# A change to a kernel

A Trainium2 kernel in raw Bass. Each change is traced through the code before it is run; then its result is given, and at the end why.

## The inputs

From the reference program:

~~~python
kernel_name = 'mk_gps_d1_gnn_r8_5b1157'
~~~

The reference program's inputs, by name, type and shape:

~~~text
x: float32 [1250, 768]
src: int32 [40000]
dst: int32 [40000]
edge_type_3: int32 [40000]
L0_gnn_W1: float32 [3, 768, 768]
L0_gnn_q1: float32 [768, 4]
L0_gnn_k1: float32 [768, 4]
L0_gnn_b1: float32 [768]
L0_gnn_W2: float32 [3, 768, 768]
L0_gnn_q2: float32 [768, 1]
L0_gnn_k2: float32 [768, 1]
L0_gnn_b2: float32 [768]
L0_mix_W_qkv: float32 [768, 2304]
L0_mix_b_qkv: float32 [2304]
L0_mix_W_out: float32 [768, 768]
L0_mix_b_out: float32 [768]
L0_ffn_weight_t: int8 [768, 768]
L0_ffn_bias: float32 [768]
~~~

## The kernel

This version passes the check below. Parts that the changes do not touch are left out, as marked.

~~~python
from contextlib import ExitStack
import concourse.bass as bass
from concourse import mybir
F32 = mybir.dt.float32
F16 = mybir.dt.float16
BF16 = mybir.dt.bfloat16
I32 = mybir.dt.int32
I8 = mybir.dt.int8
U16 = mybir.dt.uint16
ALU = mybir.AluOpType
ACT = mybir.ActivationFunctionType
AX = mybir.AxisListType
ds = bass.ds
P = 128
N = 1250
D = 768
E = 40000
R = 3
H = 4
HD = D // H
K6 = D // P
NB = -(-N // P)
NPAD = NB * P
TAIL = N - (NB - 1) * P
WD = 42
WK = WD * R
NW = -(-N // WD)
ND = NW * WD
DB = 3 * WD
NDB = ND // DB
DTAIL = N - (NDB - 1) * DB
ET = 125
NT = E // ET
CW = 384
# ... lines 35 to 37 left out
V2_0 = U2 + 2
EARLY = 5
# ... lines 40 to 45 stand in the diff
WN = 21
NWN = ND // WN
KN = WN * R
QN = NB * KN
QH = QN // 2
NTAB = 64
# ... lines 52 to 60 stand in the diff
MAXG = -(-NT // TG)
AW = P + 2
A_STEP = 4096
MAGIC = 12582912.0
def build(nc, x, src, dst, et, W1, q1, k1, b1, W2, q2, k2, b2, Wqkv, bqkv, Wo, bo, wf, bf, W1t, W2t, out):
    ctx = ExitStack()
    with ctx:
# ... lines 68 to 71 left out
        def keep(name, shape, dt, size):
            n = size
            for s in shape[1:]:
                n *= s
            t = nc.alloc_sbuf_tensor_at(name, shape, dt, offset=used[0])
            used[0] += -(-n // 32) * 32
            return t
        def place(name, shape, dt, offset):
            return nc.alloc_sbuf_tensor_at(name, shape, dt, offset=base + KEEP + -(-offset // 32) * 32)
        ident = keep("ident", [P, P], F32, 4)
        ident16 = keep("ident16", [P, P], F16, 2)
        identb = keep("identb", [P, P], BF16, 2)
# ... lines 84 to 90 stand in the diff
        mv = keep("mv", [P, 2, 2], F32, 4)
        rstd = keep("rstd", [P, 2, 1], F32, 4)
        bq_col = keep("bq_col", [P, K6], F32, 4)
        cst = keep("cst", [P, 4], F32, 4)
# ... lines 95 to 97 left out
        tick = keep("tick", [P, 2], F32, 4)
        ones = keep("ones", [P, P], F32, 4)
        tabrow = keep("tabrow", [1, NTAB], I32, 4)
        wqk_hi = keep("wqk_hi", [P, K6, 2 * R * H], F16, 2)
        wqk_lo = keep("wqk_lo", [P, K6, 2 * R * H], F16, 2)
        wqk2_hi = keep("wqk2_hi", [P, K6, 2 * R], F16, 2)
        wqk2_lo = keep("wqk2_lo", [P, K6, 2 * R], F16, 2)
        codeT = keep("codeT", [P, NTP], F32, 4)
        sloT = keep("sloT", [P, NTP], F32, 4)
        zrow = keep("zrow", [P, QH], F16, 2)
        assert used[0] <= base + KEEP, used
        xt_hi = place("xt_hi", [P, K6, NPAD], F16, 0)
        xt_lo = place("xt_lo", [P, K6, NPAD], F16, 15360)
        wst = [place(f"wst{j}", [P, K6, CW], F32, 30720 + 9216 * j) for j in range(2)]
        w_hi = [place(f"w_hi{j}", [P, K6, CW], F16, 49152 + 4608 * j) for j in range(2)]
        w_lo = [place(f"w_lo{j}", [P, K6, CW], F16, 58368 + 4608 * j) for j in range(2)]
# ... lines 114 to 130 left out
        sel = place("sel", [2 * R * H, H, 2, R, WN], F32, 195840)
        kq = place("kq", [2 * R * H, NPAD], F32, 190720)
# ... lines 133 to 135 left out
        oh_q = place("oh_q", [P, TG, QN], F16, 190720)
        oh_p = place("oh_p", [P, TG, P], F16, 200800)
        cb = [place(f"cb{j}", [P, QN], U16, 185344 + 1280 * j) for j in range(2)]
        cc_ = [place(f"cc{j}", [P, QN], U16, 145408 + 1280 * j) for j in range(2)]
        ev = [place(f"ev{j}", [P, CW], F32, 67584 + 1536 * j) for j in range(2)]
        ev2 = [place(f"ev2_{j}", [P, 2, CW], F16, 67584 + 1536 * j) for j in range(2)]
        hn = [place(f"hn{j}", [P, NDB, CW], F32, 72288 + 15360 * j) for j in range(2)]
        kq2 = place("kq2", [2 * R, NPAD], F32, 82944)
        CT = place("CT", [P, NWN, NB, R, WN], U16, 127008)
        assert 127008 + NWN * QN * 2 <= 202900
# ... lines 146 to 153 stand in the diff
        tmm = place("tmm", [P, 3, 2], F32, 108832)
        tbc = place("tbc", [P, 3, 2, NTAB], F32, 108864)
        srow = place("srow", [NTAB, 2, NT], F32, 110400)
# ... lines 157 to 162 left out
        ltri = place("ltri", [NTAB, NTAB], F32, 118176)
        e_blk = place("e_blk", [P, 3, ET], F32, 118432)
# ... lines 165 to 171 stand in the diff
        mx = place("mx", [32, H, WD], F32, 113376)
        mx2 = place("mx2", [32, H, WD], F32, 114048)
        tq = place("tq", [32, 2, R * H, WD], F32, 114720)
        xrh = [place(f"xrh{j}", [P, R, NB, XH], F32, (72288, 0)[j]) for j in range(2)]
        qbc = [place(f"qbc{j}", [P, 2, ND], F32, 95456 + 10080 * j) for j in range(2)]
        vb = [place(f"vb{j}", [P, ND], F32, 23168 + 5056 * j) for j in range(2)]
# ... lines 178 to 185 left out
        qb2 = [place(f"qb2_{j}", [P, 2, R, GW], F32, 101568 + 6048 * j) for j in range(2)]
        v2 = [place(f"v2_{j}", [P, GW], F32, 113664 + 1024 * j) for j in range(2)]
# ... lines 188 to 211 left out
        ps = ctx.enter_context(nc.psum_tensor("ps", [P, 8, 512], F32))
        ps16 = ps[:, :, :].bitcast(F16)
        psb = ps[:, :, :].bitcast(BF16).rearrange("p b n -> p (b n)")
        def scratch(name, shape, dt):
            return nc.dram_tensor(name, shape, dt, kind="Internal").ap()
# ... lines 217 to 221 left out
        mb_d = scratch("mb_d", (NW, WK, ND), BF16)
# ... lines 223 to 228 left out
        def sub(t, i):
            v = t[:, ds(i, 1)]
            if len(v.shape) == 2:
                return v
            names = "abcd"[:len(v.shape) - 2]
            return v.rearrange(f"p o {' '.join(names)} -> p (o {names[0]}) {' '.join(names[1:])}")
# ... lines 235 to 247 left out
        w_lo_done = sem("w_lo_done")
        g_done = sem("g_done")
        g_free = sem("g_free")
# ... lines 251 to 267 left out
        acc_out = sem("acc_out")
# ... lines 269 to 272 left out
        ev_out = [sem(f"ev_out{j}") for j in range(2)]
        wqk_step = sem("wqk_step")
        kc_done = sem("kc_done")
        kc_free = sem("kc_free")
        kl_done = sem("kl_done")
        kr_done = sem("kr_done")
        kr_out = sem("kr_out")
# ... lines 280 to 288 left out
        sel_done = sem("sel_done")
        kb_mm = sem("kb_mm")
        kb_done = sem("kb_done")
# ... lines 292 to 298 left out
        ct_in = [sem(f"ct_in{j}") for j in range(2)]
        mt_done = sem("mt_done")
        mt_tr = sem("mt_tr")
        mb_done = sem("mb_done")
        mb_out = [sem(f"mb_out{j}") for j in range(2)]
        mk_step = sem("mk_step")
# ... lines 305 to 314 left out
        x_done = sem("x_done")
# ... lines 316 to 354 left out
        def weights_free(eng, c):
            if c < C_Q:
                eng.wait_ge(g_done, NB * (c + 1))
            elif c < C_O:
                eng.wait_ge(q_done, 3 * NRG * (c - C_Q + 1))
# ... lines 360 to 376 stand in the diff
            count = eng.snap((word >> 9) & 127, min_val=1, max_val=MAXG)
            first = eng.snap(word >> 16, min_val=0, max_val=NWN * MAXG)
            return tile0, count, first
# ... lines 380 to 387 left out
        def store_window(sp, w, stage, u):
            sp.wait_ge(ct_ev, w + 2)
            sp.dma_start(ct_d[:, ds(w, 1), :].rearrange("p o n -> p (o n)"), stage[u][:, :]).then_inc(ct_out[u], 16)
# ... lines 391 to 398 stand in the diff
                         ev[j][:, :].rearrange("p (h n) -> p h n", h=2)).then_inc(ev_out[j], 16)
        CH2 = [W2[r, :, c * CW:(c + 1) * CW].rearrange("(k p) n -> p k n", p=P) for r in range(R) for c in range(2)]
        C_Q, C_O, C_X = 4, 6, 8
        C_2 = C_X + 2 * R
        def weights_load(sp, m):
            sp.wait_ge(w_hi_done, C_X + m - 1)
            sp.wait_ge(w_lo_done, C_X + m - 1)
            sp.dma_start(wst[m % 2][:, :, :], CH[C_X + m]).then_inc(w_in[m % 2], 16)
# ... lines 407 to 413 left out
        def store_h(sp, h, parts=(0, 1)):
            for q in parts:
                b0, b1 = PARTS[q]
# ... lines 417 to 442 left out
        def _(sp):
# ... lines 444 to 504 left out
            for i in range(NB):
                for w in block_windows(i):
                    store_window(sp, w, cc_, (w - W_Q) % 2)
# ... lines 508 to 514 stand in the diff
            sp.wait_ge(xb_done, NB + 1)
            sp.wait_ge(ct_out[0], 16 * 36 + 16)
# ... lines 517 to 520 left out
            weights_load(sp, 1)
            for c in range(2):
                with sp.Fori(0, NB // 2) as ii:
                    for j in range(2):
# ... lines 525 to 569 stand in the diff
            for h in range(H):
                if h >= 2:
# ... lines 572 to 591 left out
                sp.dma_start(wst[m][:, :, :], CH2[m]).then_inc(w_in[m], 16)
            for q in range(2):
# ... lines 594 to 600 stand in the diff
                for r in range(R):
                    sp.dma_start(kbc2[u * KN + r * WN:u * KN + (r + 1) * WN, :],
                                 kq2_d[R + r, 0:ND].unsqueeze(0).to_broadcast([WN, ND])).then_inc(k2_in, 16)
            sp.dma_start(qr2[0:NW, :, :], kq2_d[0:R, 0:ND].rearrange("a (w d) -> w a d", d=WD)).then_inc(q2_in, 16)
# ... lines 605 to 656 left out
        def _(pool):
# ... lines 658 to 683 left out
            def w_lo_part(c):
                pool.wait_ge(w_hi_done, c + 1)
                pool.wait_ge(w_lo_done, c)
                if c >= 2:
                    weights_free(pool, c - 2)
                pool.tensor_tensor(w_lo[c % 2][:, :, :], wst[c % 2][:, :, :], w_hi[c % 2][:, :, :], ALU.subtract).then_inc(w_lo_done, 1)
# ... lines 690 to 702 left out
            pool.memset(sel[:, :, :, :, :], 0.0).then_inc(sel_done, 1)
            pool.wait_ge(sel_done, 1)
            for h in range(H):
                for u in range(2):
# ... lines 707 to 714 stand in the diff
                pool.memset(pf[j][:, ND:ND + 4], 0.0).then_inc(one_done, 1)
            pool.wait_ge(mm_done, H * R * NB + 2)
            pool.memset(xt_hi[:, :, ND:NPAD], 0.0)
            pool.memset(xt_lo[:, :, ND:NPAD], 0.0).then_inc(pad_done, 1)
# ... lines 719 to 747 left out
        def _(act):
            def w_hi_part(c):
                act.wait_ge(w_in[c % 2], 16 * (c // 2 + 1))
                if c >= 2:
                    weights_free(act, c - 2)
                act.activation(w_hi[c % 2][:, :, :], wst[c % 2][:, :, :], ACT.Copy).then_inc(w_hi_done, 1)
# ... lines 754 to 809 left out
            for i in range(NB):
                for hf in range(2):
                    act.wait_ge(y_tr, 2 * i + hf + 1)
                    act.activation(yt_hi[:, 3 * hf:3 * hf + 3, i * P:(i + 1) * P], ps[:, 2 + hf, 0:3 * P].rearrange("p (k n) -> p k n", k=3),
                                   ACT.Copy).then_inc(y_hi, 1)
                for w in block_windows(i):
                    late_out(w)
# ... lines 817 to 874 stand in the diff
                    act.wait_ge(hm_step, 2 * h + step // 3 + 1)
                    if h >= 1:
                        act.wait_ge(hf_done, 2 * h)
                    act.activation(he_e[0:DB, b0:b1, :], he_m[0:DB, b0:b1, :], ACT.Relu, scale=-1.0).then_inc(hx_step, 1)
# ... lines 879 to 891 left out
            def pair(i, ss, sums_of=None):
                a, n = i % R * H + i // R, i * NB + 2 * ss
                for j in range(2):
                    act.wait_ge(v_step, n + j + 1)
                    act.activation(tb[j][:, :], qbc[i % 2][:, 1, :], ACT.Exp, bias=sub(kcol_leak, 2 * ss + j)[:, a:a + 1]).then_inc(y_exp, 1)
                if sums_of is not None:
# ... lines 898 to 904 stand in the diff
                    act.wait_ge(qb_in[i % 2], 16 * (i // 2 + 1))
# ... lines 906 to 919 left out
            def ht_hi(hf):
                for k, b in enumerate(BLOCKS):
                    n = hf * NDB + k
                    act.wait_ge(tr_done, 2 * NB + n + 1)
                    act.activation(xt_hi[:, 3 * hf:3 * hf + 3, b * DB:(b + 1) * DB],
                                   ps[:, n % 4, 0:3 * DB].rearrange("p (k n) -> p k n", k=3), ACT.Copy).then_inc(th_done, 1)
            w_hi_part(C_2)
            ht_hi(0)
# ... lines 928 to 938 stand in the diff
                    for j in range(2):
                        n = (2 * R + m) * NB + 2 * ii + j
                        act.wait_ge(ev_out[j], 16 * ((2 * R + m) * NB // 2 + ii) + 16)
                        act.wait_ge(g_done, 6 * NB + n + 1)
                        act.activation(ev2[j][:, 1, :], ps[:, 6 + j, 0:CW], ACT.Copy).then_inc(xr_hi, 1)
# ... lines 944 to 983 left out
        def _(dve):
# ... lines 985 to 1070 left out
            with dve.Fori(0, NB // 2) as ii:
                for j in range(2):
                    row_stats(sub(X, 2 * ii + j), j, 2 * ii + j, mv[:, j, :])
                for j in range(2):
# ... lines 1075 to 1077 left out
                    dve.tensor_scalar(xn[j][:, :], sub(X, i), mv[:, j, 0:1], rstd[:, j, :], ALU.subtract, ALU.mult).then_inc(ln_done, 1)
                for j in range(2):
                    for hf in range(2):
                        lo_half(2 * ii + j, j, hf)
            for i in range(len(PARTS_OF)):
                dve.sem_inc(oh_free[i], 1)
            def one_hots(w, tile0, count, first):
                with dve.Fori(0, count) as jj:
                    n1 = dve.snap(first + jj + 1)
                    t0 = nc.s_assert_within(tile0 + TG * jj, 0, NTP - TG, skip_runtime_bounds_check_because="tile0 + TG * count <= NT + TG - 1 for every window of the table")
                    for i, (u0, u1) in enumerate(PARTS_OF):
                        dve.wait_ge(oh_free[i], n1)
                        for u in range(u0, u1):
                            dve.tensor_scalar(oh_q[0:ET, u, :], pat[0:ET, :], codeT[0:ET, ds(t0 + u, 1)], neg_w[0:ET, ds(w, 1)],
                                              ALU.subtract, ALU.is_equal)
                            last = dve.tensor_scalar(oh_p[0:ET, u, :], iota_l[0:ET, :], sloT[0:ET, ds(t0 + u, 1)], None, ALU.is_equal)
                        last.then_inc(oh_rdy[i], 1)
            def w_lo_part(c):
                dve.wait_ge(w_hi_done, c + 1)
                dve.wait_ge(w_lo_done, c)
                weights_free(dve, c - 2)
                dve.tensor_tensor(w_lo[c % 2][:, :, :], wst[c % 2][:, :, :], w_hi[c % 2][:, :, :], ALU.subtract).then_inc(w_lo_done, 1)
# ... lines 1100 to 1185 left out
            for i in range(NB):
# ... lines 1187 to 1195 left out
                if i >= NB - 2:
                    w_lo_part(C_O + i - (NB - 2))
            dve.wait_ge(wqk_step, 2)
            dve.tensor_tensor(wqk_lo[:, :, :], ps[:, 4, 0:K6 * 2 * R * H].rearrange("p (k n) -> p k n", k=K6), wqk_hi[:, :, :],
# ... lines 1200 to 1210 stand in the diff
                    with dve.Fori(i0, i1) as ii:
                        for j in range(2):
                            i = 2 * ii + j
                            dve.wait_ge(g_done, 4 * NB + c * NB + i + 1)
                            dve.tensor_tensor(sub(X, i)[:, c * CW:(c + 1) * CW], ps[:, 6 + j, 0:CW], sub(X, i)[:, c * CW:(c + 1) * CW],
# ... lines 1216 to 1241 stand in the diff
                dve.wait_ge(q_sem, q_count)
                dve.wait_ge(t_step, t0 + 1)
                qv = qr[0:NW, :, :].rearrange("p (r h) d -> p r h d", r=R)
# ... lines 1245 to 1268 left out
            def head_z(h, q):
                b0, b1 = PARTS[q]
# ... lines 1271 to 1328 left out
            def ht_lo(hf):
                for k, b in enumerate(BLOCKS):
                    n = hf * NDB + k
                    dve.wait_ge(th_done, 2 * NB + n + 1)
                    dve.tensor_tensor(xt_lo[:, 3 * hf:3 * hf + 3, b * DB:(b + 1) * DB],
                                      ps[:, n % 4, 0:3 * DB].rearrange("p (k n) -> p k n", k=3),
                                      xt_hi[:, 3 * hf:3 * hf + 3, b * DB:(b + 1) * DB], ALU.subtract).then_inc(tl_done, 1)
            ht_lo(0)
            for q in range(2):
# ... lines 1338 to 1344 stand in the diff
                    dve.wait_ge(k2_in, 96)
                with dve.Fori(0, NB // 2) as ii:
                    for j in range(2):
                        dve.wait_ge(xr_hi, m * NB + 2 * ii + j + 1)
                        dve.tensor_tensor(ev2[j][:, 0, :], ps[:, 6 + j, 0:CW], ev2[j][:, 1, :], ALU.subtract).then_inc(g_free, 1)
# ... lines 1350 to 1377 left out
            def weights_part(g, r, ss):
                n = U2 + (g * R + r) * NB + 2 * ss
                for j in range(2):
                    s = 2 * ss + j
# ... lines 1382 to 1388 stand in the diff
                    dve.wait_ge(plo_done, n - U2 + j + 1)
                    dve.scalar_tensor_tensor(p2[j][:, :].rearrange("p (w d) -> p w d", d=WN), v2[j][:, :].rearrange("p (w d) -> p w d", d=WN), 2.0,
                                             CT[:, g * GN:(g + 1) * GN, ds(2 * ss + j, 1), r, :].rearrange("p w o d -> p w (o d)"),
# ... lines 1392 to 1439 left out
        def _(pe):
# ... lines 1441 to 1462 left out
            def product(c, t_hi, t_lo, i, bank):
                hi, lo = w_hi[c % 2], w_lo[c % 2]
                for k in range(K6):
                    a_hi, a_lo = t_hi[:, k, ds(i * P, P)], t_lo[:, k, ds(i * P, P)]
                    pe.matmul(ps[:, bank, 0:CW], a_hi, hi[:, k, :], start=(k == 0), stop=False)
                    pe.matmul(ps[:, bank, 0:CW], a_hi, lo[:, k, :], start=False, stop=False)
                    last = pe.matmul(ps[:, bank, 0:CW], a_lo, hi[:, k, :], start=False, stop=(k == K6 - 1))
                return last
# ... lines 1471 to 1577 left out
            def node_columns(hi, lo, n):
                for i in range(NB):
                    o = ps[:, 4, i * n:(i + 1) * n]
                    for k in range(K6):
                        a_hi, a_lo = xt_hi[:, k, i * P:(i + 1) * P], xt_lo[:, k, i * P:(i + 1) * P]
                        pe.matmul(o, a_hi, hi[:, k, :], start=(i == 0 and k == 0), stop=False, skip_group_check=True)
# ... lines 1584 to 1601 stand in the diff
                with pe.Fori(0, NB // 2) as ii:
# ... lines 1603 to 1654 stand in the diff
                out = [ps[:, bank_of(h, b), b % 2 * (HD + 1):(b % 2 + 1) * (HD + 1)] for b in range(NDB)]
                pe.wait_ge(p_done, n + 3)
                for b in range(NDB):
                    if first and h >= 1 and b == PARTS[0][0]:
                        pe.wait_ge(he_done, 2 * h - 1)
                    mm = pe.matmul(out[b], pf[j][:, b * DB:b * DB + P], x, start=(first and b % 2 == 0), stop=False, skip_group_check=True)
# ... lines 1661 to 1672 left out
            for hf in range(2):
                pe.wait_ge(hn_in[hf], 16)
                for i, b in enumerate(BLOCKS):
# ... lines 1676 to 1679 left out
                    for k in range(3):
                        last = pe.transpose(ps[:, n % 4, k * DB:(k + 1) * DB], hn[hf][0:DB, b, k * P:(k + 1) * P], ident[0:DB, 0:DB])
# ... lines 1682 to 1689 stand in the diff
                with pe.Fori(0, NB // 2) as ii:
                    for j in range(2):
                        pe.wait_ge(g_free, 12 * NB + m * NB + 2 * ii + j + 1)
# ... lines 1693 to 1699 stand in the diff
            def unit_products2(g, r, s, j, first):
                rows = x2[r]
                def cols(a, b):
                    return rows[:, ds(s, 1), a:b].rearrange("p o n -> p (o n)")
                for b in range(2):
                    bank = 4 * (g % 2) + 2 * b
                    p_hi, p_lo = ph2[j][:, b * DB:b * DB + P], pl2[j][:, b * DB:b * DB + P]
                    for p, off, n1 in ((p_hi, D, 1), (p_hi, 0, 0), (p_lo, D, 1)):
                        start = first and p is p_hi and n1 == 1
                        pe.matmul(ps[:, bank, 0:CW], p, cols(off, off + CW), start=start, stop=False, skip_group_check=True)
                        mm = pe.matmul(ps[:, bank + 1, 0:CW + n1], p, cols(off + CW, off + D + n1), start=start, stop=False, skip_group_check=True)
# ... lines 1711 to 1731 left out
            def ffn_product(b):
# ... lines 1733 to 1736 left out
                for hf in range(2):
                    for k in range(K6):
                        mm = pe.matmul(ps[0:DB, 4 + 2 * j + hf, 0:CW], fqt[j][:, k, 0:DB], wf16[:, k, hf * CW:(hf + 1) * CW],
# ... lines 1740 to 1755 left out
def kernel(**inputs):
# ... lines 1757 to 1762 left out
    for name in _INS:
# ... lines 1764 to 1768 left out
        args.append(nc.dram_tensor(f"in_{name}", a.shape, _mybir.dt.from_np(a.dtype), kind="ExternalInput").ap())
    for name in ("W1", "W2"):
        a = _np.ascontiguousarray(arrays[f"in_L0_gnn_{name}"].transpose(0, 2, 1))
        arrays[f"in_{name}t"] = a
        args.append(nc.dram_tensor(f"in_{name}t", a.shape, F32, kind="ExternalInput").ap())
# ... lines 1774 to 1777 left out
~~~

## The check

Each version is built for the chip and then run in the instruction-level simulator with its race detector on. The run must end, and the outputs must be finite and agree with the reference within bounds. A version can fail by a data race, a semaphore race, a deadlock, NaN or inf, wrong values, a read of memory that it has not written, or a refusal by the build. The simulator fills memory that was never written with NaN and refuses most reads of bytes that still belong to an earlier tile.

## Change 1, to the kernel above

~~~diff
--- before.py
+++ after.py
@@ -40,6 +40,7 @@
 PARTS = ((4, NDB), (0, 4))
 BLOCKS = [b for b0, b1 in PARTS for b in range(b0, b1)]
 NRG = 4
+ROWS = ((0, 4), (4, 8), (8, NB))
 RG = NPAD // NRG
 BIG = -1e30
 GW = 2 * DB
@@ -52,9 +53,13 @@
 GN = GW // WN
 NG = ND // GW
 M2_0 = 1
-KEEP = 9504
+KEEP = 9984
 WT_TILES = 2 * R * K6
 PW = 25
+PM = 3 * K6
+S0 = 2 * PM
+SW = 32
+S1 = S0 + SW * NW
 TG = 7
 PARTS_OF = ((0, 2), (2, 4), (4, 6), (6, 7))
 NTP = NT + 8
@@ -84,7 +89,7 @@
         pat = keep("pat", [P, QN], U16, 2)
         iota_l = keep("iota_l", [P, P], F16, 2)
         neg_w = keep("neg_w", [P, NWN], F32, 4)
-        kcol = keep("kcol", [P, NB, R * H], F32, 4)
+        kcol = keep("kcol", [P, NB, 2 * R * H], F32, 4)
         kcol_leak = keep("kcol_leak", [P, NB, R * H], F32, 4)
         mkt = keep("mkt", [P, H, NW], F32, 4)
         stat = keep("stat", [P, 2, 2, 6], F32, 4)
@@ -146,8 +151,7 @@
         mt = [place(f"mt{j}", [P, NB, WK], BF16, 70656 + 2528 * j) for j in range(2)]
         mb = [place(f"mb{j}", [P, ND], BF16, 86816 + 2560 * j) for j in range(2)]
         kbc = place("kbc", [P, H, ND], F32, 91936)
-        tt_junk = [place(f"tt_junk{j}", [P, ND], BF16, 112096 + 2528 * j) for j in range(H // 2)]
-        mk4 = [place(f"mk4_{j}", [P, H], F32, 122208 + 32 * j) for j in range(2)]
+        tt_junk = [place(f"tt_junk{j}", [P, ND], BF16, 112096 + 2528 * j) for j in range(H)]
         e_int = place("e_int", [P, 3, 3, ET], I32, 98304)
         e_flt = place("e_flt", [P, 3, 3, ET], F32, 102816)
         e_key = place("e_key", [P, 3, ET], F32, 107328)
@@ -165,7 +169,7 @@
         e_code = place("e_code", [P, 3, ET], F32, 119936)
         e_lo = place("e_lo", [P, 3, ET], F32, 121440)
         patf = place("patf", [P, QN], F32, 122944)
-        qr = place("qr", [32, R * H, WD], F32, 119200)
+        qr = place("qr", [32, R * H, WD], F32, 122240)
         mr = place("mr", [32, H, WK], F32, 107328)
         al = place("al", [32, R, H, WD], F32, 109344)
         al2 = place("al2", [32, R, H, WD], F32, 111360)
@@ -360,17 +364,10 @@
             else:
                 eng.wait_ge(g_done, NB * (c - 1))
         CH = chunks()
-        def w1_segments():
-            out, p = [], 0
-            while p < NW // 2:
-                def chunk(w):
-                    return 2 * w // NB if w < PW else None
-                q = p + 1
-                while q < NW // 2 and q not in (1, NW // 2 - 1) and (chunk(2 * q), chunk(2 * q + 1)) == (chunk(2 * p), chunk(2 * p + 1)):
-                    q += 1
-                out.append((p, q, (chunk(2 * p), chunk(2 * p + 1))))
-                p = q
-            return out
+        def products_of(w):
+            return range((S0 + SW * w) // PM, (S0 + SW * (w + 1)) // PM)
+        def mask_bank(w):
+            return 4 if w % 2 else 1
         def window(eng, w):
             word = eng.value_load(tabrow[0:1, ds(w, 1)], min_val=0, max_val=(NWN * MAXG << 16) + (MAXG << 9) + NT)
             tile0 = eng.snap(word & 511, min_val=0, max_val=NT - 1)
@@ -391,8 +388,6 @@
         def load_windows(sp, w0, w1, which):
             sp.dma_start(CT[:, w0:w1, :, :, :].rearrange("p w a r d -> p (w a r d)"),
                          ct_d[:, w0:w1, :].rearrange("p w n -> p (w n)")).then_inc(ct_in[which], 16)
-        def splittable(p1):
-            return min(2 * R, min(4 * p1, 2 * PW) // NB + 2)
         def store_xr(sp, m, i, j):
             r, h0 = m // 2, m % 2 * 2
             sp.dma_start(xr_d[h0:h0 + 2, r, ds(i, 1), :, :].rearrange("h o p n -> p (o h) n"),
@@ -508,7 +503,7 @@
                 for t in block_tiles(i):
                     if t + 3 < WT_TILES:
                         wq_load(t + 3)
-            sp.wait_ge(kr_out, NRG)
+            sp.wait_ge(kr_out, len(ROWS))
             sp.dma_start(kq_d[:, :], kq[:, :]).then_inc(kq_st, 16)
             weights_load(sp, 0)
             sp.wait_ge(y_lo, 2 * NB)
@@ -525,45 +520,43 @@
                         i = 2 * ii + j
                         sp.wait_ge(g_free, 4 * NB + c * NB + i + 3)
                         sp.dma_start(acc_d[ds(i * P, P), c * CW:(c + 1) * CW], sub(X, i)[:, c * CW:(c + 1) * CW]).then_inc(acc_out, 16)
-            sp.wait_ge(kb_mm, 1)
+            sp.wait_ge(g_done, 6 * NB)
             load_windows(sp, 0, 2, 0)
             sp.dma_start(qr[0:NW, :, :], kq_d[0:R * H, 0:ND].rearrange("a (w d) -> w a d", d=WD)).then_inc(qr_in, 16)
             sp.wait_ge(kb_mm, H)
             load_windows(sp, 50, NWN, 1)
-            loaded = 4
-            for m in range(2, loaded):
-                weights_load(sp, m)
-            for p0, p1, chunk in w1_segments():
-                with sp.Fori(p0, p1) as wi:
-                    for jw in range(2):
-                        w = 2 * wi + jw
-                        sp.wait_ge(mb_done, w + 3)
-                        sp.dma_start(mb_d[ds(w, 1), :, :].rearrange("o p n -> (o p) n"), mb[jw][0:WK, :]).then_inc(mb_out[jw], 16)
-                        if chunk[jw] is not None:
-                            for j in range(2):
-                                sp.wait_ge(g_free, 6 * NB + 2 * w + j + 3)
-                                store_xr(sp, chunk[jw], 2 * w + j - NB * chunk[jw], j)
-                for m in range(loaded, min(2 * R, splittable(p1) + 2)):
-                    weights_load(sp, m)
-                loaded = min(2 * R, splittable(p1) + 2)
-            def last_stores(v0, v1):
-                with sp.Fori(v0, v1) as v:
-                    for j in range(2):
-                        sp.wait_ge(g_free, 6 * NB + 2 * v + j + 3)
-                        store_xr(sp, 2 * R - 1, 2 * v + j - NB * (2 * R - 1), j)
-            last_stores(PW, PW + 2)
+            weights_load(sp, 2)
+            def store_mask(w):
+                sp.wait_ge(mb_done, w + 1)
+                sp.dma_start(mb_d[w, :, :], mb[w % 2][0:WK, :]).then_inc(mb_out[w % 2], 16)
+            def store_product(n):
+                sp.wait_ge(g_free, 6 * NB + n + 3)
+                store_xr(sp, n // NB, n % NB, n % 2)
+            store_mask(0)
+            for n in range(2):
+                store_product(n)
+            for w in range(NW):
+                if w >= 1:
+                    store_mask(w)
+                for n in products_of(w):
+                    store_product(n)
+                if w in (2, 8, 14):
+                    weights_load(sp, 3 + w // 6)
+            for n in range(S1 // PM, S1 // PM + 2):
+                store_product(n)
             for j in range(2):
                 sp.wait_ge(ev_out[j], 16 * PW + 16)
-                sp.wait_ge(mb_out[j], 16 * NW // 2 + 16)
-            sp.wait_ge(mk_step, 5 * NW + 10)
-            sp.wait_ge(mt_tr, NW + 2)
+                sp.wait_ge(mb_out[j], 16 * NW // 2)
+            sp.wait_ge(mk_step, H * NW)
+            sp.wait_ge(mt_tr, NW)
             load_head(sp, 0)
             sp.wait_ge(t_step, 14)
             sp.dma_start(tq_d.rearrange("s a (w d) -> w (s a) d", d=WD), tq[0:NW, :, :, :].rearrange("w s a d -> w (s a) d")).then_inc(tq_st, 16)
-            last_stores(PW + 2, PW + 3)
+            store_product(S1 // PM + 2)
             sp.wait_ge(tq_st, 16)
             load_table(sp, 0)
-            last_stores(PW + 3, PW + NB // 2)
+            for n in range(S1 // PM + 3, 2 * R * NB):
+                store_product(n)
             for j in range(2):
                 sp.wait_ge(ev_out[j], 16 * (PW + NB // 2) + 16)
             sp.dma_start(b1_bc[:, :], b1.unsqueeze(0).to_broadcast([P, D])).then_inc(b1_in, 16)
@@ -594,7 +587,7 @@
                 store_h(sp, H - 1, (q,))
                 sp.wait_ge(h_st, 16 * (2 * H - 1 + q))
                 load_h(sp, 1, *PARTS[q], 1 + q)
-            sp.wait_ge(kr_out, 2 * NRG)
+            sp.wait_ge(kr_out, 2 * len(ROWS))
             sp.dma_start(kq2_d[:, :], kq2[:, :]).then_inc(kq2_st, 16)
             sp.wait_ge(kq2_st, 16)
             for u in range(2):
@@ -707,8 +700,6 @@
                     last = pool.affine_select(out=sel[:, h, u, :, :], in_=sel[:, h, u, :, :], compare_op=ALU.not_equal, fill=1.0, base=-(R * H + h),
                                               pattern=[[-H, R], [0, WN]], channel_multiplier=1)
             last.then_inc(sel_done, 1)
-            for m in range(2, 2 * R):
-                w_lo_part(C_X + m)
             pool.wait_ge(g_done, 12 * NB)
             for j in range(2):
                 pool.memset(xrh[j][:, :, :, HD:HD + 1].rearrange("p r b o -> p (r b) o"), 1.0)
@@ -817,58 +808,62 @@
             act.wait_ge(wt_used, WT_TILES)
             act.activation(wqk_hi[:, :, :], ps[:, 4, 0:K6 * 2 * R * H].rearrange("p (k n) -> p k n", k=K6), ACT.Copy).then_inc(wqk_step, 1)
             act.activation(wqk2_hi[:, :, :], ps[:, 5, 0:K6 * 2 * R].rearrange("p (k n) -> p k n", k=K6), ACT.Copy).then_inc(wqk_step, 1)
-            for g in range(NRG):
+            for g, (b0, b1) in enumerate(ROWS):
                 act.wait_ge(kr_done, g + 1)
-                act.activation(kq[:, g * RG:(g + 1) * RG], ps[0:2 * R * H, g, 0:RG], ACT.Copy).then_inc(kr_out, 1)
+                act.activation(kq[:, b0 * P:b1 * P], ps[0:2 * R * H, g, 0:(b1 - b0) * P], ACT.Copy).then_inc(kr_out, 1)
             act.wait_ge(kc_free, 1)
-            act.activation(kcol_leak[:, :, :], kcol[:, :, :], ACT.Copy, scale=0.2).then_inc(kl_done, 1)
+            act.activation(kcol_leak[:, :, :], kcol[:, :, R * H:2 * R * H], ACT.Copy, scale=0.2).then_inc(kl_done, 1)
             act.sem_inc(ev_out[0], 16)
             act.sem_inc(ev_out[1], 16)
-            act.sem_inc(mb_out[0], 16)
-            act.sem_inc(mb_out[1], 16)
-            act.sem_inc(mb_done, 2)
-            act.sem_inc(mt_tr, 2)
             w_hi_part(C_X)
+            def node_values(n):
+                h = H - 1 - n
+                b = 3 - 3 * (n % 2)
+                act.wait_ge(kb_mm, n + 1)
+                act.activation(kbc[0:WK, h, :].rearrange("p (q n) -> p q n", q=3), ps[0:WK, b:b + 3, 0:ND // 3], ACT.Copy).then_inc(kb_done, 1)
+            act.wait_ge(g_done, 6 * NB)
+            node_values(0)
+            node_values(1)
+            act.wait_ge(acc_out, 16 * 2 * NB)
+            act.wait_ge(ct_in[0], 16 * 4)
+            def xr_part(n):
+                act.wait_ge(ev_out[n % 2], 16 * (n // 2) + 16)
+                act.wait_ge(g_done, 6 * NB + n + 1)
+                act.activation(ev[n % 2][:, :], ps[:, 6 + n % 2, 0:CW], ACT.Copy).then_inc(g_free, 1)
+                if n % NB == NB - 1 and n // NB + 2 < 2 * R:
+                    w_hi_part(C_X + n // NB + 2)
+            def mask(w):
+                if w >= 2:
+                    act.wait_ge(mt_tr, w - 1)
+                act.activation(mt[w % 2][:, :, :].rearrange("p a (u k) -> p u a k", u=2),
+                               CT[:, 2 * w:2 * w + 2, :, :, :].rearrange("p u a r d -> p u a (r d)"),
+                               ACT.Relu, bias=cst[:, 3:4], scale=BIG).then_inc(mt_done, 1)
+            def mask_out(w):
+                o = 1024 * mask_bank(w)
+                act.wait_ge(mt_tr, w + 1)
+                if w >= 2:
+                    act.wait_ge(mk_step, H * (w - 1))
+                    act.wait_ge(mb_out[w % 2], 16 * (w // 2))
+                act.activation(mb[w % 2][0:WK, :], psb[0:WK, o:o + ND], ACT.Copy).then_inc(mb_done, 1)
+            mask(0)
+            node_values(2)
+            mask_out(0)
+            mask(1)
+            node_values(3)
+            xr_part(0)
             w_hi_part(C_X + 1)
-            for n, h in enumerate(range(H - 1, -1, -1)):
-                act.wait_ge(kb_mm, n + 1)
-                if n == 2:
-                    act.wait_ge(acc_out, 16 * 2 * NB)
-                act.activation(kbc[0:WK, h, :].rearrange("p (q n) -> p q n", q=3), ps[0:WK, 3 * (n % 2):3 * (n % 2) + 3, 0:ND // 3], ACT.Copy).then_inc(kb_done, 1)
-            act.wait_ge(ct_in[0], 16 * 4)
-            def xr_part(n, k, j):
-                act.wait_ge(ev_out[j], 16 * k + 16)
-                act.wait_ge(g_done, 6 * NB + n + 1)
-                act.activation(ev[j][:, :], ps[:, 6 + j, 0:CW], ACT.Copy).then_inc(g_free, 1)
-            def mask(w, jw):
-                act.wait_ge(mt_tr, w + 1)
-                act.activation(mt[jw][:, :, :].rearrange("p a (u k) -> p u a k", u=2),
-                               CT[:, ds(2 * w, 2), :, :, :].rearrange("p u a r d -> p u a (r d)"),
-                               ACT.Relu, bias=cst[:, 3:4], scale=BIG).then_inc(mt_done, 1)
-            split = 2
-            mask(0, 0)
-            for p0, p1, chunk in w1_segments():
-                if p0 < 12 <= p1:
-                    act.wait_ge(ct_in[1], 16)
-                with act.Fori(p0, p1) as wi:
-                    for jw in range(2):
-                        w = 2 * wi + jw
-                        after = p1 < NW // 2 or jw == 0
-                        act.wait_ge(mt_tr, w + 3)
-                        act.wait_ge(mk_step, 5 * w + 5)
-                        act.wait_ge(mb_out[jw], 16 * wi + 16)
-                        act.activation(mb[jw][0:WK, :], psb[0:WK, 1024 * (4 - 2 * jw):1024 * (4 - 2 * jw) + ND], ACT.Copy).then_inc(mb_done, 1)
-                        if after:
-                            mask(w + 1, 1 - jw)
-                        if chunk[jw] is not None:
-                            for j in range(2):
-                                xr_part(2 * w + j, w, j)
-                for m in range(split, splittable(p1)):
-                    w_hi_part(C_X + m)
-                split = splittable(p1)
-            with act.Fori(PW, PW + NB // 2) as v:
-                for j in range(2):
-                    xr_part(2 * v + j, v, j)
+            xr_part(1)
+            for w in range(NW):
+                if w >= 1:
+                    mask_out(w)
+                    if w == 20:
+                        act.wait_ge(ct_in[1], 16)
+                    if w + 1 < NW:
+                        mask(w + 1)
+                for n in products_of(w):
+                    xr_part(n)
+            for n in range(S1 // PM, 2 * R * NB):
+                xr_part(n)
             def head_tail(h, step):
                 b0, b1 = PARTS[step // 3]
                 if step % 3 == 0:
@@ -898,7 +893,7 @@
                     head_sums(sums_of)
                 for j in range(2):
                     act.wait_ge(p_done, n + j + 1)
-                    act.activation(vb[j][:, :], qbc[i % 2][:, 0, :], ACT.Exp, bias=sub(kcol, 2 * ss + j)[:, a:a + 1]).then_inc(x_done, 1)
+                    act.activation(vb[j][:, :], qbc[i % 2][:, 0, :], ACT.Exp, bias=sub(kcol, 2 * ss + j)[:, R * H + a:R * H + a + 1]).then_inc(x_done, 1)
             for h in range(H):
                 for r in range(R):
                     i = h * R + r
@@ -928,11 +923,11 @@
             for step in range(6):
                 head_tail(H - 1, step)
             ht_hi(1)
-            for g in range(NRG):
-                act.wait_ge(kr_done, NRG + g + 1)
-                act.activation(kq2[:, g * RG:(g + 1) * RG], ps[0:2 * R, g, 0:RG], ACT.Copy).then_inc(kr_out, 1)
+            for g, (b0, b1) in enumerate(ROWS):
+                act.wait_ge(kr_done, len(ROWS) + g + 1)
+                act.activation(kq2[:, b0 * P:b1 * P], ps[0:2 * R, g, 0:(b1 - b0) * P], ACT.Copy).then_inc(kr_out, 1)
             act.wait_ge(kc_free, 2)
-            act.activation(kcol_leak[:, :, 0:R], kcol[:, :, 0:R], ACT.Copy, scale=0.2).then_inc(kl_done, 1)
+            act.activation(kcol_leak[:, :, 0:R], kcol[:, :, R:2 * R], ACT.Copy, scale=0.2).then_inc(kl_done, 1)
             w_hi_part(C_2 + 1)
             for m in range(2 * R):
                 with act.Fori(0, NB // 2) as ii:
@@ -1200,11 +1195,11 @@
                               ALU.subtract).then_inc(wqk_step, 1)
             dve.tensor_tensor(wqk2_lo[:, :, :], ps[:, 5, 0:K6 * 2 * R].rearrange("p (k n) -> p k n", k=K6), wqk2_hi[:, :, :],
                               ALU.subtract).then_inc(wqk_step, 1)
+            dve.wait_ge(kc_done, 1)
+            dve.tensor_copy(kcol[:, :, :], ps[:, 4, 0:NB * 2 * R * H].rearrange("p (i n) -> p i n", i=NB)).then_inc(kc_free, 1)
             dve.wait_ge(xb_done, 1)
             for i in range(NB):
                 dve.tensor_tensor(X[:, i, :], X[:, i, :], bsum[:, :], ALU.add).then_inc(xb_done, 1)
-            dve.wait_ge(kc_done, 1)
-            dve.tensor_copy(kcol[:, :, :], ps[:, 4, 0:NB * 2 * R * H].rearrange("p (i n) -> p i n", i=NB)[:, :, R * H:2 * R * H]).then_inc(kc_free, 1)
             dve.wait_ge(xb_done, NB + 1)
             for c in range(2):
                 for i0, i1 in ((0, 1), (1, NB // 2)):
@@ -1216,26 +1211,19 @@
                                               ALU.add).then_inc(g_free, 1)
                     if c == 1 and i0 == 0:
                         w_lo_part(C_X)
-            w_lo_part(C_X + 1)
-            dve.sem_inc(mk_step, 10)
-            dve.wait_ge(kb_done, H)
-            def maxima(w, jw):
-                dve.wait_ge(mb_done, w + 3)
-                dve.wait_ge(mk_step, 5 * w + 10)
-                for h in range(H):
-                    if h % 2 == 0:
-                        if h:
-                            dve.wait_ge(mk_step, 5 * w + 10 + h)
-                        dve.memset(tick[:, jw:jw + 1], 0.0)
-                    dve.tensor_tensor_reduce(out=tt_junk[h % 2][0:WK, :], in0=kbc[0:WK, h, :], in1=mb[jw][0:WK, :], scale=1.0, scalar=2 * BIG,
-                                             op0=ALU.subtract, op1=ALU.max, accum_out=mk4[jw][0:WK, h:h + 1]).then_inc(mk_step, 1)
-            def keep_maxima(w, jw):
-                dve.wait_ge(mk_step, 5 * w + 14)
-                dve.tensor_copy(mkt[0:WK, :, ds(w, 1)].rearrange("p h o -> p (h o)"), mk4[jw][0:WK, :]).then_inc(mk_step, 1)
-            with dve.Fori(0, NW // 2) as wi:
-                for jw in range(2):
-                    maxima(2 * wi + jw, jw)
-                    keep_maxima(2 * wi + jw, jw)
+            for w in range(NW):
+                dve.wait_ge(mb_done, w + 1)
+                for k, h in enumerate(range(H - 1, -1, -1)):
+                    if k % 2 == 0:
+                        if w >= 1:
+                            dve.wait_ge(mk_step, H * w + k - 2)
+                        dve.memset(tick[:, k // 2:k // 2 + 1], 0.0)
+                    if w == 0:
+                        dve.wait_ge(kb_done, k + 1)
+                    dve.tensor_tensor_reduce(out=tt_junk[k][0:WK, :], in0=kbc[0:WK, h, :], in1=mb[w % 2][0:WK, :], scale=1.0, scalar=2 * BIG,
+                                             op0=ALU.subtract, op1=ALU.max, accum_out=mkt[0:WK, h, w:w + 1]).then_inc(mk_step, 1)
+                if w in (0, 6, 12, 17, 23):
+                    w_lo_part(C_X + 1 + w // 6 + (w == 17))
             def softmax_tables(t0, nh, tr_count, q_sem, q_count, mr, qr, al, al2, mx, mx2, tq):
                 dve.wait_ge(t_tr, tr_count)
                 dve.tensor_copy(mr[0:NW, :, :], ps[0:NW, 0, 0:nh * WK].rearrange("p (h k) -> p h k", h=nh)).then_inc(t_step, 1)
@@ -1338,7 +1326,7 @@
                 head_out(H - 1, q, *PARTS[q])
             ht_lo(1)
             dve.wait_ge(kc_done, 2)
-            dve.tensor_copy(kcol[:, :, 0:R], ps[:, 4, 0:NB * 2 * R].rearrange("p (i n) -> p i n", i=NB)[:, :, R:2 * R]).then_inc(kc_free, 1)
+            dve.tensor_copy(kcol[:, :, 0:2 * R], ps[:, 4, 0:NB * 2 * R].rearrange("p (i n) -> p i n", i=NB)).then_inc(kc_free, 1)
             dve.sem_inc(mk2_step, 4)
             for m in range(2 * R):
                 if m == M2_0:
@@ -1382,7 +1370,7 @@
                     dve.wait_ge(p_done, n + j + 1)
                     dve.tensor_scalar(v2[j][:, :], qb2[g % 2][:, 1, r, :], sub(kcol_leak, s)[:, r:r + 1], None, ALU.add).then_inc(v_step, 1)
                     dve.wait_ge(v_step, V2_0 + 2 * (n - U2 + j) + 1)
-                    dve.scalar_tensor_tensor(v2[j][:, :], qb2[g % 2][:, 0, r, :], sub(kcol, s)[:, r:r + 1], v2[j][:, :],
+                    dve.scalar_tensor_tensor(v2[j][:, :], qb2[g % 2][:, 0, r, :], sub(kcol, s)[:, R + r:R + r + 1], v2[j][:, :],
                                              ALU.add, ALU.max).then_inc(v_step, 1)
                 for j in range(2):
                     dve.wait_ge(x_done, n + j + 1)
@@ -1584,18 +1572,23 @@
                         pe.matmul(o, a_hi, lo[:, k, :], start=False, stop=False, skip_group_check=True)
                         last = pe.matmul(o, a_lo, hi[:, k, :], start=False, stop=(k == K6 - 1), skip_group_check=True)
                 last.then_inc(kc_done, 1)
-            def node_rows(hi, lo, n):
-                for g in range(NRG):
-                    for k in range(K6):
-                        for step, (w, t) in enumerate(((hi, xt_hi), (hi, xt_lo), (lo, xt_hi))):
-                            last = pe.matmul(ps[0:n, g, 0:RG], w[:, k, :], t[:, k, g * RG:(g + 1) * RG], start=(k == 0 and step == 0),
-                                             stop=(k == K6 - 1 and step == 2))
+            def node_rows(n, layer):
+                pe.wait_ge(kc_free, layer)
+                for g, (b0, b1) in enumerate(ROWS):
+                    for i in range(b0, b1):
+                        last = pe.transpose(ps[0:n, g, (i - b0) * P:(i - b0 + 1) * P], kcol[:, i, 0:n], ident[:, :])
                     last.then_inc(kr_done, 1)
             pe.wait_ge(wqk_step, 4)
             node_columns(wqk_hi, wqk_lo, 2 * R * H)
             pe.wait_ge(y_lo, 2 * NB)
-            node_rows(wqk_hi, wqk_lo, 2 * R * H)
+            node_rows(2 * R * H, 1)
             pe.wait_ge(ct_ev, NWN + 1)
+            def node_values(n):
+                h = H - 1 - n
+                for q in range(3):
+                    last = pe.matmul(ps[0:WK, 3 - 3 * (n % 2) + q, 0:ND // 3], sel[:, h, :, :, :].rearrange("p u r d -> p (u r d)"),
+                                     kq[:, q * ND // 3:(q + 1) * ND // 3], start=True, stop=True)
+                last.then_inc(kb_mm, 1)
             for c in range(2):
                 cc = C_O + c
                 pe.wait_ge(w_lo_done, cc + 1)
@@ -1603,52 +1596,55 @@
                     for j in range(2):
                         pe.wait_ge(g_free, 4 * NB + c * NB + 2 * ii + j + 1)
                         product(cc, yt_hi, yt_lo, 2 * ii + j, 6 + j).then_inc(g_done, 1)
-            def mask_rows(w, jw):
+                if c == 0:
+                    pe.wait_ge(kc_free, 1)
+                    pe.wait_ge(kr_out, len(ROWS))
+                    pe.wait_ge(sel_done, 2)
+                    node_values(0)
+                    node_values(1)
+            def mask_rows(w):
                 pe.wait_ge(mt_done, w + 1)
-                pe.wait_ge(mb_done, w + 1)
+                if w >= 2:
+                    pe.wait_ge(mb_done, w - 1)
                 for a in range(NB):
                     n = min(P, ND - a * P)
-                    o = 1024 * (4 - 2 * jw) + a * P
-                    last = pe.transpose(psb[0:WK, o:o + n], mt[jw][0:n, a, :], identb[0:n, 0:n])
+                    o = 1024 * mask_bank(w) + a * P
+                    last = pe.transpose(psb[0:WK, o:o + n], mt[w % 2][0:n, a, :], identb[0:n, 0:n])
                 last.then_inc(mt_tr, 1)
-            pe.wait_ge(kc_free, 1)
-            pe.wait_ge(kr_out, NRG)
-            pe.wait_ge(sel_done, 2)
-            for n, h in enumerate(range(H - 1, -1, -1)):
-                if n >= 2:
-                    pe.wait_ge(kb_done, n - 1)
-                for q in range(3):
-                    last = pe.matmul(ps[0:WK, 3 * (n % 2) + q, 0:ND // 3], sel[:, h, :, :, :].rearrange("p u r d -> p (u r d)"),
-                                     kq[:, q * ND // 3:(q + 1) * ND // 3], start=True, stop=True)
-                last.then_inc(kb_mm, 1)
-            pe.wait_ge(kb_done, H)
-            mask_rows(0, 0)
-            for p0, p1, chunk in w1_segments():
-                for c in chunk:
-                    if c is not None:
-                        pe.wait_ge(w_lo_done, C_X + c + 1)
-                with pe.Fori(p0, p1) as wi:
-                    for jw in range(2):
-                        w = 2 * wi + jw
-                        after = p1 < NW // 2 or jw == 0
-                        if chunk[jw] is not None:
-                            for j in range(2):
-                                pe.wait_ge(g_free, 6 * NB + 2 * w + j + 1)
-                                product(C_X + chunk[jw], xt_hi, xt_lo, 2 * w + j - NB * chunk[jw], 6 + j).then_inc(g_done, 1)
-                        if after:
-                            mask_rows(w + 1, 1 - jw)
-            def last_products(v0, v1):
-                with pe.Fori(v0, v1) as v:
-                    for j in range(2):
-                        pe.wait_ge(g_free, 6 * NB + 2 * v + j + 1)
-                        product(C_X + 2 * R - 1, xt_hi, xt_lo, 2 * v + j - NB * (2 * R - 1), 6 + j).then_inc(g_done, 1)
-            pe.wait_ge(w_lo_done, C_X + 2 * R)
-            last_products(PW, PW + 2)
-            pe.wait_ge(mk_step, 5 * NW + 10)
+            def product_steps(q0, q1):
+                for q in range(q0, q1):
+                    n, k, step = q // PM, q % PM // 3, q % 3
+                    c, i = C_X + n // NB, n % NB
+                    if q % PM == 0:
+                        if i == 0:
+                            pe.wait_ge(w_lo_done, c + 1)
+                        pe.wait_ge(g_free, 6 * NB + n + 1)
+                    w = w_lo[c % 2] if step == 1 else w_hi[c % 2]
+                    a = xt_lo if step == 2 else xt_hi
+                    mm = pe.matmul(ps[:, 6 + n % 2, 0:CW], a[:, k, i * P:(i + 1) * P], w[:, k, :], start=(q % PM == 0), stop=(q % PM == PM - 1))
+                    if q % PM == PM - 1:
+                        mm.then_inc(g_done, 1)
+            product_steps(0, PM)
+            pe.wait_ge(kb_done, 1)
+            node_values(2)
+            pe.wait_ge(kb_done, 2)
+            mask_rows(0)
+            product_steps(PM, PM + PM // 2)
+            pe.wait_ge(mb_done, 1)
+            node_values(3)
+            product_steps(PM + PM // 2, S0)
+            for w in range(NW):
+                product_steps(S0 + SW * w, S0 + SW * (w + 1))
+                if w < 2:
+                    pe.wait_ge(kb_done, w + 3)
+                if w + 1 < NW:
+                    mask_rows(w + 1)
+            product_steps(S1, S1 + 2 * PM)
+            pe.wait_ge(mk_step, H * NW)
             for h in range(H):
                 last = pe.transpose(ps[0:NW, 0, h * WK:(h + 1) * WK], mkt[0:WK, h, :], ident[0:WK, 0:WK])
             last.then_inc(t_tr, 1)
-            last_products(PW + 2, PW + NB // 2)
+            product_steps(S1 + 2 * PM, 2 * R * NB * PM)
             pe.wait_ge(one_done, 2)
             def unit_products(n, h, r, s, j, first):
                 x = xrh[h % 2][:, r, :, :][:, ds(s, 1), :].rearrange("p o n -> p (o n)")
@@ -1682,8 +1678,8 @@
                     last.then_inc(tr_done, 1)
             pe.wait_ge(tl_done, 4 * NB + 4)
             pe.wait_ge(pad_done, 1)
-            node_rows(wqk2_hi, wqk2_lo, 2 * R)
             node_columns(wqk2_hi, wqk2_lo, 2 * R)
+            node_rows(2 * R, 2)
             for m in range(2 * R):
                 cc = C_2 + m
                 pe.wait_ge(w_lo_done, cc + 1)
@@ -1693,7 +1689,7 @@
                         product(cc, xt_hi, xt_lo, 2 * ii + j, 6 + j).then_inc(g_done, 1)
                 if m == 2 * R - 2:
                     pe.wait_ge(mk2_step, 2 * NW + 4)
-                    pe.wait_ge(kr_out, 2 * NRG)
+                    pe.wait_ge(kr_out, 2 * len(ROWS))
                     pe.transpose(ps[0:NW, 0, 0:WK], mkt[0:WK, 0, :], ident[0:WK, 0:WK]).then_inc(t_tr, 1)
             pe.wait_ge(one_done, 4)
             pe.wait_ge(t_step, 16)
~~~

### Trace

**Step 1. The diff, in order.**
- `ROWS` is added: three node-block groups.
- `KEEP` goes from 9504 to 9984. `PM=18`, `S0=36`, `SW=32`, `S1=36+32*30=996`.
- `kcol` is widened to 24 columns per block.
- `tt_junk` becomes four buffers, `mk4` goes, and `qr` moves to 122240.
- `w1_segments` is replaced by `products_of` and `mask_bank` (banks 1 and 4).
- SP: `kr_out` counts change, the mask and product stores are unrolled, and weight loads come at w = 2, 8, 14.
- Pool: the loop `w_lo_part(C_X + m)` for m = 2..5 is removed.
- ACT: `kq` evictions, `node_values`, `xr_part`, `mask`, `mask_out`. Exp bias columns are shifted.
- DVE: the `kcol` copy moves earlier, the maxima are unrolled, and `w_lo_part` is called at `w in (0, 6, 12, 17, 23)`.
- PE: `node_rows` becomes transposes, and products are cut into matmul steps between masks.

**Step 2. Space.** `kcol` was 10\*12\*4 = 480 bytes and is now 960, so growth is 480, which equals the rise of `KEEP`. `CT` ends at 127008+75600 = 202608, plus 9984 gives 212592 above `base`. The Trainium skill gives about 208 KiB usable, 212992 bytes. A few hundred bytes remain; `base` stands in lines left out, so this stays a small open risk. `tt_junk[3]` covers 119680 to 122200, and `qr` covers 122240 to 124256, below `CT` at 127008. These do not overlap.

**Step 3. Does `kq` keep its meaning?** `node_columns` writes 24 values per node in bank 4. DVE copies all 240 columns after `kc_done` 1. PE waits `kc_free` 1 and transposes `kcol[:, i, 0:24]` into `ps[0:24, g, ...]`. Groups hold 512, 512 and 256 fp32 columns, so each fits one bank. `kr_done` rises by 3, and ACT copies `b0*P:b1*P`. The exp bias reads `R*H + a`, the same columns the old copy selected. In layer 2 columns 0:6 are copied and `R + r` is read; the count waits are 2 for `kc_free` and 6 for `kr_out`. Values and counts agree.

**Step 4. Banks of `node_values` and masks.** `node_values(0)` uses banks 3-5 and `(1)` banks 0-2, after `kr_out` 3, `kc_free` 1 and the earlier `ct_ev` wait. `(2)` reuses 3-5 after `kb_done` 1. `mask_rows(0)` takes banks 1,2 after `kb_done` 2. `(3)` takes 0-2 after `mb_done` 1. `mask_rows(1)` takes 4,5 after `kb_done` 3, and `mask_rows(2)` takes 1,2 after `kb_done` 4. From then on `mb_done, w - 1` shows that mask w-2 left the same pair. No bank collision follows.

**Step 5. Could the counters of products be met by the wrong engine?** Product n waits `g_free` 61+n. Both DVE (output projection) and ACT (`xr_part`) increment it. ACT first passes `acc_out, 16 * 2 * NB`, and the last of those stores waits `g_free` 62, so every DVE increment has landed before ACT's first. `store_product(n)` waits 63+n, which is `xr_part(n)`. Product 55 finishes at step 1008, and `products_of(29)` ends at 996//18 = 55, exclusive, so the tail from 55 joins without a gap.

**Step 6. Maxima.** Mask w waits `mb_done, w + 1`. At k=0 it waits `4w-2`, at k=2 `4w`, which cover `tick` and the junk buffers of the previous mask. `mask_out(w)` waits `mk_step` 4(w-1), so `mb[w % 2]` was read by mask w-2. The final `H * NW` = 120 is reached.

**Step 7. Low weight parts.** With Pool's loop gone, DVE must build chunks `C_X+1` to `C_X+5`, that is 9 to 13. The argument is `C_X + 1 + w // 6 + (w == 17)`:
- w=0: 9+0+0 = 9.
- w=6: 9+1 = 10.
- w=12: 9+2 = 11.
- w=17: 9+2+1 = 12.
- w=23: 9+3+0 = 12.

23//6 is 3, and `w == 17` is false there. Chunk 12 is built twice and chunk 13 never. Does another printed line build 13? Pool's loop was the only one; DVE's earlier printed calls, `w_lo_part(C_O + i - (NB - 2))` and `w_lo_part(C_X)`, build chunks 6 to 8. None does.

**Step 8. Does the second call stall?** `w_lo_part(12)` waits `w_hi_done` 13 (ACT after `xr_part(29)`), `w_lo_done` 12 (already 13), and `weights_free(10)`, `g_done` 90. All are met. It runs and takes `w_lo_done` to 14, so PE's `w_lo_done, c + 1` for chunk 13 also passes. No deadlock arises.

**Step 9. What does it touch?** It writes `w_lo[0]`. DVE reaches it after mask 23's maxima, behind `mb_done` 24, hence behind `mask_rows(23)`, which PE issues after step 36+32\*23 = 772. Chunk 12 is products 40 to 49, steps 720 to 900. From step 772 to 899 PE still reads `w_lo[0]` in every `step == 1` matmul.

Is anything ordering these? PE's waits there are `g_free` from ACT, `mt_done`, and `mb_done`. `mask_rows(24)` waits `mb_done` 23, `mask_rows(25)` 24, and `mask_rows(26)` 25. `mask_out(24)` needs `mk_step` 92 and `mask_out(25)` 96, both raised before the extra subtraction. So PE may read while DVE writes. On DVE's side the call awaits `g_done` 90, which says products 0 to 29 are done, not 40 to 49, and the earlier `mb_done` 24 covers PE only through step 771. The write and the reads are unordered.

**Step 10. The value consequence.** Products 50 to 59 use `w_lo[13 % 2]` = `w_lo[1]`, still holding chunk 11's low part, with chunk 13's high part. The last relation's half of `xr` is off by fp16 rounding remainders of the weights. That is finite and small, perhaps inside the bounds. The rewrite of `w_lo[0]` itself yields the same bytes, so only the race detector would object to it.

**Step 11. Remaining waits.** `weights_load(3)` at w=2 needs `w_hi_done` and `w_lo_done` 10, given by `xr_part(0)`'s follower and DVE w=0. Load 4 at w=8 needs 11, with DVE w=6 and product 9 (done in w=4). Load 5 at w=14 needs 12, with DVE w=12 and product 19 (w=10). `mb_out` ends at 16\*15 = 240, as awaited. No cycle appears.

**Step 12. Weighing.** The index slip at w=23 is fixed by arithmetic. Its first consequence is the DVE write of `w_lo[0]` against PE's reads of the same bytes in products 42 to 49, with no semaphore between. The stale low part for chunk 13 comes later and may be too small to fail the comparison. The forecast is a data race.

Verdict before the run: it fails with a data race (chance of passing: 4 in 100).

### Result

The version failed with a data race.

~~~text
RaceCondition: Single-core race (core 0)
WRITE(w_lo0_82) without proper synchronization with prior op READ(w_lo0_82) which is PE instruction #4265, but this WRITE is only synchronized with PE instructions through #4215.
Prior Instruction I-16345 :  PE Matmult out=[dt.float32@ps_set+3584:[[4096, 128], [1, 384]]] in=[dt.float16@w_lo0_82_set:[[2304, 128], [1, 384]], dt.float16@xt_hi_76_set+640:[[7680, 128], [1, 128]]] start_tensor_calc=False stop_tensor_calc=False tile_size=(128, 128) tile_position=(0, 0) 
Current Instruction I-8480 : DVE TensorTensor wait:S[g_done]>=90 out=[dt.float16@w_lo0_82_set:[[2304, 128], [1, 2304]]] in=[dt.float32@wst0_78_set:[[2304, 128], [1, 2304]], dt.float16@w_hi0_80_set:[[2304, 128], [1, 2304]]] op=AluOpType.subtract  update:S[w_lo_done]++1
~~~

## Trying a fix

Steps 7 and 9 found this fault: at `w == 23` the call is `w_lo_part(12)`, whose `g_done` >= 90 and target `w_lo0_82` the message shows. PE #4265 reads it; the write is ordered only through #4215. Index 13 is needed there.

~~~diff
--- before.py
+++ after.py
@@ -1224,5 +1224,5 @@
                                              op0=ALU.subtract, op1=ALU.max, accum_out=mkt[0:WK, h, w:w + 1]).then_inc(mk_step, 1)
                 if w in (0, 6, 12, 17, 23):
-                    w_lo_part(C_X + 1 + w // 6 + (w == 17))
+                    w_lo_part(C_X + 1 + (w + 1) // 6)
             def softmax_tables(t0, nh, tr_count, q_sem, q_count, mr, qr, al, al2, mx, mx2, tq):
                 dve.wait_ge(t_tr, tr_count)
~~~

The new index gives 9, 10, 11, 12 and 13. Chunk 13 writes `w_lo[1]` after `g_done` 100, when chunk 11 has been read; `w_hi_done` 14 follows `xr_part(39)` at w=21, and its products start at w=27. Counts and space stay unchanged. The main risk is a later fault in the head or layer 2 code, where the failed run had not yet arrived; the printed waits there agree. Chance of passing: 84 in 100.

The patched version passed the check.

That chunks 9 to 13 are now each built once follows from the index at the five windows; the passing run shows that the race is gone. This cures the fault and adds no wait; every part of the change is kept. The passing run does not measure what the stale low part would have cost, and the patched version was not run on a chip. Moving the last two windows to 18 and 24 with `w // 6` alone would give the same five indices, but that was not run.

## Why change 1 failed

The rule is in the code: `weights_free` for `c - 2` guards only the buffer's previous chunk, so each chunk may be built once and before its own products start. Pool's removed loop over m = 2 to 5 kept to that.

On a chip the rewrite stores identical bytes, but products 50 to 59 would use chunk 11's low part; whether that error exceeds the bounds is not run.

The trace in hindsight. The forecast was right. Step 7 decided it by evaluating the index at all five windows, and step 9 by showing that nothing orders the second write against products 42 to 49; the read in the message, product 45, lies in that range. Step 2 left `base` open because its lines are left out; the simulator runs show that the build accepted the space. The second consequence, in steps 7 and 10, the missing low part of chunk 13, is absent from the patched version.

To carry over. When calls that fill a double buffer are placed at hand-picked loop indices and their argument is computed from the index, evaluate the argument at every one: each chunk must come exactly once, because the reuse wait guards only the buffer's previous chunk, and a count such as `w_lo_done` does not tell which chunk was built.
